# A change to a kernel

A Trainium2 kernel in raw Bass. Each change is traced through the code before it is run; then its result is given, and at the end why.

## The inputs

The reference program's inputs, by name, type and shape:

~~~text
L0_attn_x: float32 [16, 256, 128]
L0_attn_Wq: float32 [128, 128]
L0_attn_bq: float32 [128]
L0_attn_Wk: float32 [128, 128]
L0_attn_bk: float32 [128]
L0_attn_Wv: float32 [128, 128]
L0_attn_bv: float32 [128]
L0_attn_Wo: float32 [128, 128]
L0_attn_bo: float32 [128]
L0_ffn_norm1_w: float32 [128]
L0_ffn_norm2_w: float32 [128]
L0_ffn_wq: float32 [128, 128]
L0_ffn_wk: float32 [128, 128]
L0_ffn_wv: float32 [128, 128]
L0_ffn_wo: float32 [128, 128]
L0_ffn_router_w: float32 [128, 8]
L0_ffn_sh_gate: float32 [128, 256]
L0_ffn_sh_up: float32 [128, 256]
L0_ffn_sh_down: float32 [256, 128]
L0_ffn_e_gate: float32 [8, 128, 256]
L0_ffn_e_up: float32 [8, 128, 256]
L0_ffn_e_down: float32 [8, 256, 128]
L1_attn_W: float32 [400, 128]
L1_ffn_router_w: float32 [8, 128]
L1_ffn_router_b: float32 [8]
L1_ffn_experts_inter: float32 [7, 128, 512]
L1_ffn_experts_out: float32 [7, 512, 128]
~~~

## The kernel

This version passes the check below. Parts that the changes do not touch are left out, as marked.

~~~python
import functools
from collections import namedtuple
from contextlib import ExitStack
import concourse.bass as bass
from concourse import mybir
import numpy as np
F32 = mybir.dt.float32
F16 = mybir.dt.float16
BF16 = mybir.dt.bfloat16
I32 = mybir.dt.int32
U32 = mybir.dt.uint32
ALU = mybir.AluOpType
ACT = mybir.ActivationFunctionType
AX = mybir.AxisListType
ds = bass.ds
P = 128
NB, S, D = 16, 256, 128
NT = NB * S
NTILE = NT // P
# ... lines 20 to 22 left out
NE = 8
F0 = 256
F1 = 512
# ... lines 26 to 31 left out
C_IDENT = 0
# ... lines 33 to 35 left out
C_COL = C_AFTER + P
K_QUERY, K_KEY = 0, 1
# ... lines 38 to 68 left out
        self.eng, self.sem, self.per, self.b, self.k = eng, sem, per, b, 0
# ... lines 70 to 80 left out
class Choice:
# ... lines 82 to 93 left out
        self.two = sb("two", [P, NTILE], F32)
        self.gap = sb("gap", [P, NTILE], F32)
    def step(self, dve, lk, cst, part, k):
# ... lines 97 to 102 left out
        one, two, gap = self.one[:, part], self.two[:, part], self.gap[:, part]
# ... lines 104 to 148 left out
class Region:
    def __init__(self, nc, at, end):
        self.nc, self.at, self.end = nc, -(-at // 32) * 32, end
    def __call__(self, name, shape, dt):
        size = WIDTH[dt]
        for n in shape[1:]:
            size *= n
        tile = self.nc.alloc_sbuf_tensor_at(name, shape, dt, offset=self.at)
        self.at += -(-size // 32) * 32
        assert self.at <= self.end, (name, self.at, self.end)
        return tile
SOFT_STEPS = 2 * NB
SOFT_BYTES = 34 * 1024
WEIGHTED_BYTES = 12 * 6 * P * 4
# ... lines 163 to 171 left out
def soft_layers(nc, region, take, X, XB, cst, QK, Vx, weights, experts, split, arriving, loaded, w, cstb, dram):
# ... lines 173 to 175 left out
    with ExitStack() as ctx:
        def sb(name, shape, dt):
            return region(f"{name}S", shape, dt)
        def pb(name, shape, dt):
            return ctx.enter_context(nc.psum_tensor(f"{name}S", shape, dt))
        def sem(name):
            return take(f"{name}S")
# ... lines 183 to 190 left out
        half = sb("half", [P, 2, TC], F32)
# ... lines 192 to 198 left out
        PT = sb("PT", [P, NPT, TC * S], F32)
# ... lines 200 to 236 left out
        def bank(name):
# ... lines 238 to 286 left out
        def gpsimd(pool, guests):
            pool.memset(half[:], -0.5).then_inc(s_half, 1)
# ... lines 289 to 308 left out
            def residual(b):
                pool.wait_ge(s_pve, b + 1)
                pool.tensor_tensor(prs[:], pve[:], half[:, 0, :], ALU.pow).then_inc(s_prs, 1)
# ... lines 312 to 318 left out
                pool.tensor_tensor(xt, xt, tmp[:], ALU.add).then_inc(s_post, 1)
# ... lines 320 to 354 left out
        def turned_out(act, t):
            reach(act, full["YT"], t + 1)
            reach(act, full["PR"], t)
            act.activation(ynT[:], bank("YT")[:, 0:S], ACT.Copy).then_inc(free["YT"], 1)
# ... lines 359 to 363 left out
        def scalar(act, guests):
            def shifts(t, a):
# ... lines 366 to 368 left out
                act.activation(nm[:, a, :], bank(name)[0:8, 0:S], ACT.Copy, scale=-1.0).then_inc(free[name], 1)
            def turned_in(t):
                reach(act, full["T"], t + 1)
                reach(act, full["V"], t)
                act.activation(yT[:], bank("T")[:, 0:S], ACT.Copy).then_inc(free["T"], 1)
# ... lines 374 to 446 left out
        def take_out(dve, t):
# ... lines 448 to 454 left out
            else:
                dve.wait_ge(s_y, t + 1)
                xt = XB[:, b * TC:b * TC + TC, :]
                dve.tensor_tensor(xt, xt, ps, ALU.add).then_inc(free["PR"], 1)
# ... lines 459 to 464 left out
        def vector(dve, guests):
            def moments(t):
# ... lines 467 to 472 left out
                for c in range(TC):
                    dve.bn_stats(stats[:, c, :], rows_of(X, b)[c]).then_inc(s_ln, 1)
# ... lines 475 to 483 left out
            def low(t):
                dve.wait_ge(s_hi, t + 1)
                ps = bank("QK").rearrange("p (a s) -> p a s", a=2)
                if t < NB:
                    for k, name in enumerate(("bq", "bk")):
                        last = dve.scalar_tensor_tensor(HL[:, t % 3, 2 * k + 1, :], ps[:, k, :],
                                                        weights[0][name][:, 0:1], HL[:, t % 3, 2 * k, :],
                                                        ALU.add, ALU.subtract)
# ... lines 492 to 494 left out
            def post_moments(b):
# ... lines 496 to 502 left out
                dve.tensor_scalar(pve[:], pmv[:, :, 1], EPS_LN, None, ALU.add).then_inc(s_pve, 1)
            def largest(t, n):
# ... lines 505 to 508 left out
                at = 2 * (2 * (u % 2) + n % 2) + u // 2 % 2
                dve.tensor_reduce(mxs[:, u // 4, :, at], score_ps[:, n % 2, :].rearrange("p (c s) -> p c s", c=TC),
                                  AX.X, ALU.max).then_inc(s_max, 1)
# ... lines 512 to 530 left out
        ident = cst[:, C_IDENT:C_IDENT + P]
        def bank_free(pe, name, t):
            at = held_before(name, t)
            if at is not None:
                pe.wait_ge(free[at[0]], at[1] + 1)
        def turn_out(pe, t, a):
# ... lines 537 to 539 left out
            for c in range(TC):
                for k in range(2):
                    o = (c * 2 + k) * P
                    last = pe.transpose(bank(name)[:, o:o + P], OS[:, a, k, c * P:(c + 1) * P], ident)
            last.then_inc(full[name], 1)
        def out_turn(pe, t):
            bank_free(pe, "YT", t)
            pe.wait_ge(free["OTb"], t + 1)
            for c in range(TC):
                last = pe.transpose(bank("YT")[:, c * P:(c + 1) * P], yn[:, c, :], ident)
            last.then_inc(full["YT"], 1)
        def out_project(pe, t):
            bank_free(pe, "PR", t)
            pe.wait_ge(free["YT"], t + 1)
            for c in range(TC):
                last = pe.matmul(bank("PR")[:, c * D:(c + 1) * D], ynT[:, c * P:(c + 1) * P],
                                 weights[t // NB]["wo"][:], start=True, stop=True)
# ... lines 557 to 580 left out
        def tensor(pe, guests):
            def transposes(t):
# ... lines 583 to 586 left out
                for c in range(TC):
                    last = pe.transpose(bank("T")[:, c * P:(c + 1) * P], y[:, c, :], ident)
                last.then_inc(full["T"], 1)
            def project(t):
# ... lines 591 to 594 left out
                for k, name in enumerate(("wq", "wk")):
                    last = pe.matmul(bank("QK")[:, k * S:(k + 1) * S], weights[t // NB][name][:], yT[:],
                                     start=True, stop=True)
                last.then_inc(full["QK"], 1)
            def values(t):
                bank_free(pe, "V", t)
                for c in range(TC):
                    last = pe.matmul(bank("V")[:, c * D:(c + 1) * D], yT[:, c * P:(c + 1) * P],
                                     weights[t // NB]["wv"][:], start=True, stop=True)
                last.then_inc(full["V"], 1)
            def shift_rows(t, a):
# ... lines 606 to 608 left out
                for c in range(TC):
                    last = pe.transpose(bank(name)[0:8, c * P:(c + 1) * P], mxs[:, a, c, :], ident)
# ... lines 611 to 682 left out
def power_layer(nc, low, weighted_in, top, take, X, cst, cstb, QK, Vx, w, Y, chosen, router, bias, yd, wi, wo, gated, dram):
    NU, NE, NA, NW, WD, WU = H // 2, 4, 4, 12, 4 * P, 6 * P
# ... lines 685 to 687 left out
    with ExitStack() as ctx:
        def sb(name, shape, dt):
            region = weighted_in if name == "PT" else top if name in ("yn", "tmp", "YT") else low
            return region(f"{name}P", shape, dt)
        def pb(name, banks):
            return ctx.enter_context(nc.psum_tensor(f"{name}P", [P, banks, 512], F32))
        def sem(name):
            return take(f"{name}P")
# ... lines 696 to 700 left out
        half = sb("half", [P, TC], F32)
# ... lines 702 to 717 left out
        PT = sb("PT", [P, NW, WU], F32)
# ... lines 719 to 735 left out
        YT = sb("YT", [P, S], F32)
# ... lines 737 to 781 left out
        def bank(name, t=NB):
# ... lines 783 to 812 left out
        def batch_rows(t):
            return [X[:, t * TC + c, :] for c in range(TC)]
        def sync(sp):
# ... lines 816 to 830 left out
            rows = yd.rearrange("(t p) d -> p t d", p=P)
# ... lines 832 to 840 left out
            for t in STEPS:
# ... lines 842 to 845 left out
                if EXPERTS + 2 <= t < 2 * EXPERTS + 2:
                    e = t - EXPERTS - 2
                    sp.dma_start(wo[:, e, :, :], dram["L1_ffn_experts_out"][e].rearrange("(c f) d -> f c d", f=P))\
# ... lines 849 to 857 left out
        def fixed_rows(pool, k):
            if k == 0:
                pool.memset(half[:], -0.5).then_inc(s_zero, 1)
                pool.memset(eps[:, 0:1], EPS_POW).then_inc(s_zero, 1)
                pool.memset(eps[:, 1:2], EPS_LN).then_inc(s_zero, 1)
            elif k < 5:
                role, a = divmod(k - 1, 2)
                at = C_COL + (K_QUERY, K_KEY)[role]
                pool.tensor_copy(M[:, a, :, role, :], cst[:, at:at + 1].unsqueeze(2).to_broadcast([P, NG, S]))\
# ... lines 867 to 876 left out
        def guest_gpsimd(pool, what, t):
            if what == "fixed":
                fixed_rows(pool, t)
            elif what == "root":
# ... lines 881 to 883 left out
                pool.tensor_tensor(rs[:], ve[:], half[:], ALU.pow).then_inc(s_rs, 2)
            else:
                normalized(pool, t, int(what[-1]))
        def gpsimd(pool, guests):
# ... lines 888 to 893 left out
            def residual(t):
                pool.wait_ge(s_tmp, 2 * t + 2)
                xt = X[:, t * TC:t * TC + TC, :]
                pool.tensor_tensor(xt, xt, tmp[:], ALU.add).then_inc(s_post, 1)
# ... lines 898 to 913 left out
        def turned_in(act, t):
            reach(act, full["T"], t + 1)
            reach(act, full["V"], t)
            act.activation(yT[:], bank("T")[:, 0:S], ACT.Copy).then_inc(free["T"], 1)
        def high(act, t):
            reach(act, full["QK"], t + 1)
            act.activation(HL[:, t % 3, 0:3:2, :], bank("QK").rearrange("p (a s) -> p a s", a=2), ACT.Copy)\
               .then_inc(s_hi, 1)
        def first_part(act, t):
            reach(act, full["CS"], t + 1)
            reach(act, s_m, 96 * t)
            act.activation(parts[:, 0, :], bank("CS", t)[0:H, 0:S], ACT.Copy).then_inc(s_part, 1)
        def guest_scalar(act, what, t):
            wide = bank("V").rearrange("p (c s) -> p c s", c=TC)
# ... lines 928 to 944 left out
            elif what == "CS":
                act.wait_ge(full["CS"], t + 1)
                act.activation(fac[:, t, :, :], bank("CS", t)[:, S:S + 2 * H].rearrange("p (a h) -> p a h", a=2),
# ... lines 948 to 952 left out
        def scalar(act, guests):
            def values(t):
                reach(act, full["V"], t + 1)
                reach(act, free["V"], t)
                wide = bank("V").rearrange("p (c s) -> p c s", c=TC)
# ... lines 958 to 978 left out
            def factors(t):
                reach(act, full["CS"], t + 1)
                reach(act, s_yn, t - 2)
                act.activation(fac[:, t % 3, :, :], bank("CS")[:, S:S + 2 * H].rearrange("p (a h) -> p a h", a=2),
# ... lines 983 to 995 left out
            def route_turned(t):
                act.wait_ge(full["RT"], t + 1)
                reach(act, full["RL"], t)
                act.activation(YT[:], bank("RT")[:, 0:S], ACT.Copy).then_inc(free["RT"], 1)
# ... lines 1000 to 1058 left out
        def low_parts(dve, t):
            dve.wait_ge(s_hi, t + 1)
            dve.tensor_tensor(HL[:, t % 3, 1:4:2, :], bank("QK").rearrange("p (a s) -> p a s", a=2),
                              HL[:, t % 3, 0:3:2, :], ALU.subtract).then_inc(free["QK"], 1)
        def decay_rows(dve, t):
            dve.wait_ge(s_part, t + 1)
            reach(dve, s_m, 96 * t)
            dve.tensor_tensor(rest[:], bank("CS", t)[0:H, 0:S], parts[:, 0, :], ALU.subtract).then_inc(free["CS"], 1)
# ... lines 1067 to 1070 left out
        def guest_vector(dve, what, t):
            if what == "moments":
                moments(dve, t)
                dve.wait_ge(s_ln, 4 * t + 4)
                dve.tensor_scalar(ve[:], mv[:, :, 1], EPS_LN, None, ALU.add).then_inc(s_ve, 1)
# ... lines 1076 to 1084 left out
        def vector(dve, guests):
            def log_gates(t):
                dve.wait_ge(s_ge, 4 * t + 4)
                reach(dve, full["CS"], t)
                x = bank("V").rearrange("p (c s) -> p c s", c=TC)[:, :, D:D + H]
# ... lines 1090 to 1103 left out
            def turned(name):
                return bank(name).rearrange("p (h r) -> p h r", r=32)
# ... lines 1106 to 1120 left out
            def normalize_late(t):
                dve.wait_ge(full["OT1"], t + 1)
                dve.wait_ge(free["OT2"], t + 1)
                dve.tensor_tensor(far[:], turned("OT1")[:, :, 0:DH + 1], far[:], ALU.add).then_inc(free["OT1"], 1)
# ... lines 1125 to 1154 left out
            def take_logits(t):
                dve.wait_ge(full["RL"], t + 1)
                dve.tensor_tensor(chosen.logits[:, t * TC:t * TC + TC, :],
                                  bank("RL")[:, S:S + TC * 8].rearrange("p (c e) -> p c e", c=TC),
                                  bias[:].unsqueeze(1).to_broadcast([P, TC, 8]), ALU.add).then_inc(free["RL"], 1)
# ... lines 1160 to 1207 left out
        ident = cst[:, C_IDENT:C_IDENT + P]
        def transposes(pe, t):
            pe.wait_ge(s_y, 2 * t + 2)
            for c in range(TC):
                last = pe.transpose(bank("T")[:, c * P:(c + 1) * P], y[:, c, :], ident)
            last.then_inc(full["T"], 1)
        def project(pe, t):
            pe.wait_ge(free["T"], t + 1)
            for k, name in enumerate(("wq", "wk")):
                last = pe.matmul(bank("QK")[:, k * S:(k + 1) * S], w[name][:], yT[:], start=True, stop=True)
            last.then_inc(full["QK"], 1)
        def values_in(pe, t):
            for c in range(TC):
                last = pe.matmul(bank("V")[:, c * S:c * S + D + H], yT[:, c * P:(c + 1) * P], w["wv"][:],
                                 start=True, stop=True)
            last.then_inc(full["V"], 1)
        def cumulate(pe, t):
            pe.wait_ge(s_lg if t < EARLY_CS else free["V"], t + 1)
            pe.matmul(bank("CS", t)[0:H, 0:S], lg[:, 0, :], cst[:, C_TRI:C_TRI + S], start=True, stop=False)
            pe.matmul(bank("CS", t)[0:H, P:S], lg[:, 1, :], cst[:, C_TRI:C_TRI + P], start=False, stop=True)
            heads = [lg[:, c, :].rearrange("p (j a k) -> p a j k", j=NJ, a=2) for c in range(TC)]
            pe.matmul(bank("CS", t)[:, S:S + H], cst[:, C_AFTER:C_AFTER + P], heads[0], start=True, stop=True)
            pe.matmul(bank("CS", t)[:, S + H:S + 2 * H], cst[:, C_TRI:C_TRI + P], heads[1], start=True, stop=True)\
              .then_inc(full["CS"], 1)
        def bank_free(pe, name, t):
            at = held_before(name, t)
            if at is not None:
                pe.wait_ge(free[at[0]], at[1] + 1)
# ... lines 1236 to 1247 left out
        def tensor(pe, guests):
            def turn_out(t, a):
                name = f"OT{a}"
                pe.wait_ge(s_os, NG * t + NG)
                for g in range(NG):
                    last = pe.transpose(bank(name)[:, g * P:(g + 1) * P], OS[:, t % 2, a, g, :], ident)
                last.then_inc(full[name], 1)
            def route_turn(t):
                pe.wait_ge(s_Y, t + 1)
                for c in range(TC):
                    last = pe.transpose(bank("RT")[:, c * P:(c + 1) * P], Y[:, t * TC + c, :], ident)
                last.then_inc(full["RT"], 1)
            def route_score(t):
                pe.wait_ge(free["RT"], t + 1)
                for c in range(TC):
                    last = pe.matmul(bank("RL")[:, S + c * 8:S + c * 8 + 8], YT[:, c * P:(c + 1) * P], router[:],
# ... lines 1264 to 1378 left out
def load_weights(nc, region, take, cst, arriving, X, QK, Vx, w, weights, dram):
    with ExitStack() as ctx:
        def sem(name):
            return take(name)
        names = ["wq0", "wk0", "wv0", "wo0", "wq2", "wk2", "wv2"]
        rows = region("rows", [P, len(names), D], F32)
        gates = region("gates", [H + NE, D], F32)
        bias_v = region("bias_v", [P, 1], F32)
        bias_o = region("bias_o", [1, D], F32)
        bias_r = region("bias_r", [1, NE], F32)
        spread_v = region("spread_v", [P, P], F32)
        ones = region("ones", [NJ, NG, S], F16)
# ... lines 1391 to 1399 left out
        def sync(sp):
# ... lines 1401 to 1403 left out
            for k, (at, to) in enumerate(zip(arriving.CHUNKS, arriving.CHUNKS[1:])):
                sp.dma_start(X[:, at:to, :], xt[:, at:to, :]).then_inc(arriving.s_x[k], 16)
# ... lines 1406 to 1410 left out
            sp.dma_start(weights[1]["wo"][:], dram["L0_ffn_wo"]).then_inc(arriving.s_flat, 16)
# ... lines 1412 to 1437 left out
        def bias_tensor(pe):
            pe.wait_ge(s_spread, 1)
            pe.matmul(turned[:, 0, 0:D], spread_v[:], weights[0]["wo"][:], start=True, stop=False)
# ... lines 1441 to 1444 left out
        def vector(dve):
            for k, name in enumerate(("wq", "wk", "wv", "wo")):
# ... lines 1447 to 1468 left out
def route(nc, region, cst, chosen, idx_in, idx_out, pick, noop, yd, od):
    T, LATE, BY_ACT, QUAD = NTILE, slice(NTILE - 2 * TC, NTILE), 17, NTILE // 4
    with ExitStack() as ctx:
        take = semaphores(nc, ctx)
        def sb(name, shape, dt=F32):
            return region(f"t{name}1", shape, dt)
        def sem(name):
            return take(f"t{name}1")
        sel, m, one, two, mask = chosen.sel, chosen.m, chosen.one, chosen.two, chosen.mask
# ... lines 1478 to 1497 left out
        both = sb("both", [P, 2, T, NE])
        at = sb("at", [P, 2 * T])
# ... lines 1500 to 1515 left out
        def _(dve):
# ... lines 1517 to 1527 left out
            lk(dve.tensor_reduce(at[:], both[:].rearrange("p c t e -> p (c t) e"), AX.X, ALU.add))
            lk(dve.tensor_copy(whole[:], at[:]))
# ... lines 1530 to 1547 left out
            lk(dve.tensor_tensor(two[:], sel[:, 1, :, NE - 1], m[:, 1, :], ALU.mult))
            lk(dve.tensor_tensor(noop[:], one[:], two[:], ALU.add))
            dve.wait_ge(s_p, 2)
            lk(dve.tensor_copy(who[:].rearrange("p a n -> p (a n)"), ps[:, 1, 0:2 * NSLOT]))
            lk(dve.tensor_scalar(empty[:], who[:, 0, :], 0.0, cst[:, C_TRASH:C_TRASH + 1], ALU.is_equal, ALU.mult),
               dve.tensor_scalar(late[:], who[:, 0, :], T + 0.5, -float(NT), ALU.is_gt, ALU.mult),
               dve.tensor_scalar(pick[:, :, 0], who[:, 0, :], T + 0.5, None, ALU.is_lt),
               dve.tensor_scalar(pick[:, :, 1], who[:, 0, :], T + 0.5, None, ALU.is_gt),
               dve.scalar_tensor_tensor(number[:], who[:, 0, :], float(P), who[:, 1, :], ALU.mult, ALU.add))
            lk(dve.scalar_tensor_tensor(to[:, 0, :], number[:], -float(P), empty[:], ALU.add, ALU.add))
            lk(dve.tensor_tensor(to[:, 1, :], to[:, 0, :], late[:], ALU.add))
            lk(dve.tensor_copy(idx_out[:], to[:, 0, :]),
               dve.tensor_scalar(idx_in[:], to[:, 1, :], float(NT - 1), None, ALU.min))
        @block.gpsimd
        def _(pool):
# ... lines 1563 to 1567 left out
            for a in range(2):
                pool.tensor_tensor(pair[:, :, a, :], fours[:, :, a, 0, :], fours[:, :, a, 1, :], ALU.add).then_inc(s_made, 1)
            pool.wait_ge(s_made, 5)
            pool.tensor_tensor(quad[:], pair[:, :, 0, :], pair[:, :, 1, :], ALU.add).then_inc(s_made, 1)
# ... lines 1572 to 1596 left out
        def _(sp):
# ... lines 1598 to 1602 left out
            sp.dma_start(yd.rearrange("(t p) d -> p t d", p=P)[:, :, D:D + 2], weight[:]).then_inc(s_clear, 16)
# ... lines 1604 to 1640 left out
CAP = NT // NE
NSLOT = CAP * (NE - 1) // P
Gated = namedtuple("Gated", "gpsimd scalar vector tensor head_gpsimd head_scalar head_vector head_tensor "
                   "drain_gpsimd drain_scalar drain_vector drain_tensor turn_ps "
                   "s_route s_sg s_prod s_hid s_down s_acc routed")
def gated_layer(nc, region, take, X, XB, cst, cstb, split, norm, router, soft):
    NBLK, TB, EX, FC = 8, 4, NE + 1, F0 // P
    NQ = EX * FC
    PARTS = ((0, 0), (0, 1), (1, 0))
    NSG, NPROD, NHID = 3, 4, 4
    STEPS, UNITS, EXPERTS = range(NBLK), NBLK * NQ, NBLK * EX
    with ExitStack() as ctx:
        def sb(name, shape, dt=F32):
            return region(f"g{name}", shape, dt)
        def sem(name):
            return take(f"g{name}")
        gate_w, up_w = (split[:, k, :, :].rearrange("p l (e f) -> p l e f", e=EX) for k in range(2))
        down_w = split[:, 2, :, :].rearrange("p l (e c d) -> p l e c d", e=EX, c=FC)
# ... lines 1659 to 1675 left out
        two = sb("two", [P, TB])
# ... lines 1677 to 1680 left out
        hid = sb("hid", [P, NHID, 2, FC, 512], F16)
# ... lines 1682 to 1686 left out
        half = sb("half", [P, TB])
        tmp = sb("tmp", [P, TB, D])
        turn_ps = ctx.enter_context(nc.psum_tensor("gturn_ps", [P, 512], F32))
# ... lines 1690 to 1697 left out
        s_turn = sem("s_turn")
# ... lines 1699 to 1714 left out
        s_res = sem("s_res")
# ... lines 1716 to 1721 left out
        def unit(n):
            return n // FC % EX, n % FC
        def in_root(pool, t):
            pool.wait_ge(s_ive, t + 1)
            reach(pool, s_y, t)
            pool.tensor_tensor(irs[:], ive[:], half[:], ALU.pow).then_inc(s_irs, 1)
        def head_gpsimd(pool):
            pool.memset(half[:], -0.5).then_inc(s_half, 1)
            pool.wait_ge(s_half, 1)
            in_root(pool, 0)
        def out_root(pool, t):
            pool.wait_ge(s_ve, t + 1)
            reach(pool, s_res, t)
            pool.tensor_tensor(rs[:], ve[:], half[:], ALU.pow).then_inc(s_rs, 1)
        def low(pool, n):
            e, c = unit(n)
            pool.wait_ge(s_high, n + 1)
            pool.tensor_tensor(hid[:, n // FC % NHID, 1, c, :], prod[:, n % NPROD, :], hid[:, n // FC % NHID, 0, c, :],
# ... lines 1740 to 1756 left out
        ident = cst[:, C_IDENT:C_IDENT + P]
        def turn(pe, t):
# ... lines 1759 to 1762 left out
            for c in range(TB):
                last = pe.transpose(turn_ps[:, c * P:(c + 1) * P], y[:, c, :], ident)
            last.then_inc(s_turn, 1)
        def score(pe, t):
            pe.wait_ge(s_lo, t + 1)
            for c in range(TB):
                for k, (lw, lh) in enumerate(PARTS):
                    last = pe.matmul(turn_ps[:, c * NE:(c + 1) * NE], hT[:, t % 2, lh, c * P:(c + 1) * P],
# ... lines 1771 to 1779 left out
        def down(pe, x):
            pe.wait_ge(s_hid, FC * (x + 1))
# ... lines 1782 to 1784 left out
            for t in range(TB):
                for c in range(FC):
                    for k, (lh, lw) in enumerate(PARTS):
                        last = pe.matmul(down_ps[:, x % 2, t * D:(t + 1) * D],
                                         hid[:, x % NHID, lh, c, t * P:(t + 1) * P], down_w[:, lw, x % EX, c, :],
                                         start=(c == 0 and k == 0), stop=(c == FC - 1 and k == 2))
# ... lines 1791 to 1793 left out
        def tensor(pe, guests):
# ... lines 1795 to 1814 left out
            for t in STEPS:
                for q in range(NQ):
# ... lines 1817 to 1820 left out
                    if n % FC == 1 and n // FC >= 2:
                        down(pe, n // FC - 2)
# ... lines 1823 to 1827 left out
        def scaled(act, t):
            act.wait_ge(s_irs, t + 1)
            reach(act, s_turn, t)
# ... lines 1831 to 1833 left out
        def turned(act, t):
            if t == 0:
                act.wait_ge(soft.s_late, 8)
            act.wait_ge(s_turn, t + 1)
            reach(act, s_up, NQ * (t - 1))
            act.activation(hT[:, t % 2, 0, :], turn_ps[:], ACT.Copy, scale=norm[:, 0:1]).then_inc(s_hi, 1)
# ... lines 1840 to 1849 left out
        def high(act, n):
            e, c = unit(n)
            act.wait_ge(s_prod, n + 1)
            reach(act, s_down, n // FC - NHID + 1)
            act.activation(hid[:, n // FC % NHID, 0, c, :], prod[:, n % NPROD, :], ACT.Copy).then_inc(s_high, 1)
        def drain_scalar(act):
            high(act, UNITS - 1)
        def scalar(act, guests):
            def tanh_of_spread(t):
                act.wait_ge(s_route, ROUTE * t + SPREAD_OF)
                act.activation(two[:], one[:], ACT.Tanh, scale=0.5).then_inc(s_tanh, 1)
# ... lines 1861 to 1885 left out
        def in_moments(dve, t, parts=(0, 1)):
# ... lines 1887 to 1890 left out
            if 1 in parts:
# ... lines 1892 to 1894 left out
                dve.scalar_tensor_tensor(ive[:], isq[:], EPS_RMS, imv[:, :, 1], ALU.add, ALU.add).then_inc(s_ive, 1)
        def in_low(dve, t):
            dve.wait_ge(s_hi, t + 1)
            dve.scalar_tensor_tensor(hT[:, t % 2, 1, :], turn_ps[:], norm[:, 0:1], hT[:, t % 2, 0, :],
                                     ALU.mult, ALU.subtract).then_inc(s_lo, 1)
        def route(dve, t, part):
            pri = cst[:, C_PRI:C_PRI + NE].unsqueeze(1).to_broadcast(c8)
            lk = Link(dve, s_route, ROUTE, t)
            if part == 0:
                dve.wait_ge(s_logits, t + 1)
                lk(dve.tensor_scalar(lg[:].rearrange("p c e -> p (c e)"), turn_ps[:, 0:TB * NE], 1.0 / LIFT, None,
                                     ALU.mult))
                lk(dve.tensor_reduce(m[:, 0, :], lg[:], AX.X, ALU.max))
                lk(dve.tensor_tensor(pr[:], lg[:], wide(m[:, 0, :]), ALU.subtract))
                lk(dve.tensor_scalar(sc[:], pr[:], 0.0, None, ALU.is_equal))
            elif part == 1:
                lk.skip_to(4)
                lk(dve.tensor_tensor(sc[:], sc[:], pri, ALU.mult))
                lk(dve.tensor_reduce(two[:], sc[:], AX.X, ALU.max))
                lk(dve.tensor_tensor(sel[:, 0, :, :], sc[:], wide(two[:]), ALU.is_equal))
                lk(dve.scalar_tensor_tensor(p2[:].rearrange("p t e -> p (t e)"),
                                            sel[:, 0, :, :].rearrange("p t e -> p (t e)"), MASKED,
                                            pr[:].rearrange("p t e -> p (t e)"), ALU.mult, ALU.add))
                lk(dve.tensor_reduce(m[:, 1, :], p2[:], AX.X, ALU.max))
            elif part == 2:
# ... lines 1920 to 1922 left out
                lk(dve.tensor_reduce(two[:], sc[:], AX.X, ALU.max))
                lk(dve.tensor_tensor(sel[:, 1, :, :], sc[:], wide(two[:]), ALU.is_equal))
            elif part == 3:
                dve.wait_ge(s_tanh, 2 * t + 1)
                lk.skip_to(13)
                lk(dve.tensor_scalar(odds[:], th[:], -1.0, 1.0, ALU.mult, ALU.add))
                lk(dve.reciprocal(odds[:], odds[:]))
                lk(dve.tensor_scalar(odds[:], odds[:], 2.0, -1.0, ALU.mult, ALU.add))
                lk(dve.tensor_tensor(sc[:], odds[:], sel[:, 1, :, :], ALU.mult))
                lk(dve.tensor_reduce(total[:], odds[:], AX.X, ALU.add))
            elif part == 4:
                lk.skip_to(18)
                lk(dve.tensor_reduce(one[:], sc[:], AX.X, ALU.add))
                lk(dve.tensor_scalar(one[:], one[:], -1.0, 1.0, ALU.mult, ALU.add))
                lk(dve.reciprocal(total[:], total[:]))
                lk(dve.tensor_tensor(one[:], one[:], total[:], ALU.mult))
            else:
# ... lines 1940 to 1943 left out
                lk(dve.tensor_scalar(m[:, 0, :], two[:], half_of, half_of, ALU.mult, ALU.add))
                lk(dve.tensor_scalar(m[:, 1, :], two[:], -half_of, half_of, ALU.mult, ALU.add))
                lk(dve.tensor_tensor(sc[:], sel[:, 0, :, :], wide(m[:, 0, :]), ALU.mult))
                lk(dve.tensor_tensor(p2[:], sel[:, 1, :, :], wide(m[:, 1, :]), ALU.mult))
                lk(dve.tensor_tensor(comb[:, t % 2, :, :], sc[:], p2[:], ALU.add))
# ... lines 1949 to 1956 left out
        def add(dve, x):
# ... lines 1958 to 1960 left out
            if which == 2:
                reach(dve, s_res, b)
            for t in range(TB):
# ... lines 1964 to 1966 left out
                last = dve.scalar_tensor_tensor(acc[:, x % 3, t, :], d, by, before, ALU.mult, ALU.add)
            last.then_inc(s_acc, 1)
        def norm_moments(dve, t):
# ... lines 1970 to 1974 left out
            dve.tensor_scalar(ve[:], mv[:, :, 1], EPS_LN, None, ALU.add).then_inc(s_ve, 1)
        def norm_apply(dve, t, pieces=range(TB)):
# ... lines 1977 to 1983 left out
            xt = X[:, t * TB:t * TB + TB, :]
            dve.tensor_tensor(xt, xt, tmp[:], ALU.add).then_inc(s_res, 1)
        def drain_vector(dve, k):
            if k < 3:
                add(dve, EXPERTS - 3 + k)
# ... lines 1989 to 1992 left out
        def vector(dve, guests):
# ... lines 1994 to 1998 left out
            for t in STEPS:
                for q in range(NQ):
# ... lines 2001 to 2006 left out
                    if n % FC == 0 and n // FC >= 3:
                        add(dve, n // FC - 3)
# ... lines 2009 to 2017 left out
                        route(dve, t + 1, 0)
                    if 13 < q < 18 and has(t + 1) and t + 1 > 0:
                        route(dve, t + 1, q - 13)
                    if q == 2 and has(t) and t > 0:
                        route(dve, t, 5)
                    guests.get((t, q), nobody)()
        return Gated(gpsimd, scalar, vector, tensor, head_gpsimd, head_scalar, head_vector, head_tensor,
# ... lines 2025 to 2031 stand in the diff
        def sb(name, shape, dt=F32):
            return region(f"c{name}", shape, dt)
        def sem(name):
# ... lines 2035 to 2061 stand in the diff
        s_sum = sem("s_sum")
        s_rs = sem("s_rs")
        s_x = sem("s_x")
        s_nm = sem("s_nm")
        s_f = sem("s_f")
        s_n = sem("s_n")
        s_out = sem("s_out")
# ... lines 2069 to 2076 stand in the diff
                    sp.dma_start(got[:, c, n * TB:(n + 1) * TB, :], rows[c, :, n * TB:(n + 1) * TB, :])\
                      .then_inc(s_got[n], 16)
            ot = out.rearrange("b (c p) d -> p (b c) d", p=P)
            for n in range(NBLK):
                sp.wait_ge(s_x, n + 1)
                sp.dma_start(ot[:, TB * n:TB * n + TB, :], X[:, TB * n:TB * n + TB, :]).then_inc(s_out, 16)
            sp.wait_ge(s_out, 16 * NBLK)
        @block.gpsimd
# ... lines 2085 to 2126 stand in the diff
                for c in range(FC):
                    if e >= 1:
                        pe.wait_ge(s_hid, FC * (e - 1) + c + 1)
                    pe.matmul(hid_ps[:, c, :], wi[:, e, c * P:(c + 1) * P], xT[:, e % 2, :], start=True, stop=True)\
# ... lines 2131 to 2143 stand in the diff
            turn(0)
            for e in range(NX):
                up(e)
                if e + 1 < NX:
                    turn(e + 1)
                if e >= 1:
                    down(e - 1)
            down(NX - 1)
            def passed(n):
# ... lines 2153 to 2159 stand in the diff
                pe.wait_ge(s_got[n], 32)
                for c in range(2):
                    part = got[:, c, TB * n:TB * n + TB, :].rearrange("p t d -> p (t d)")
                    last = pe.matmul(ps[:, n, :], ident, part, start=False, stop=(c == 1))
                last.then_inc(s_sum, 1)
            pe.wait_ge(s_xT, NX)
# ... lines 2166 to 2172 stand in the diff
        @block.scalar
        def _(act):
            for e in range(NX):
                act.wait_ge(s_turn, e + 1)
                if e >= 2:
                    act.wait_ge(s_hp, FC * (e - 1))
                act.activation(xT[:, e % 2, :], turn_ps[:, e % 2, :], ACT.Copy).then_inc(s_xT, 1)
# ... lines 2180 to 2186 stand in the diff
                act.wait_ge(s_n, 2 * TB * (n + 1))
                if n >= 1:
                    act.wait_ge(s_rs, 2 * n)
                act.activation(lv[:], mv[:, part, 1], ACT.Ln, bias=eps[:, 0:1]).then_inc(s_rs, 1)
                act.wait_ge(s_rs, 2 * n + 1)
                act.activation(rs[:, part], lv[:], ACT.Exp, scale=-0.5).then_inc(s_rs, 1)
            def apply(n):
                act.wait_ge(s_nm, n + 1)
# ... lines 2195 to 2197 left out
                                          scale=rs[:, a:a + 1])
                last.then_inc(s_f, 1)
            act.wait_ge(s_ready, 1)
            for n in range(NBLK):
                root(n)
                if n >= 1:
                    apply(n - 1)
            apply(NBLK - 1)
# ... lines 2206 to 2227 stand in the diff
            slot_weights(0)
            for e in range(NX):
                if e + 1 < NX:
                    slot_weights(e + 1)
                scale(e)
                pass_through(e)
            def shift(n):
                dve.wait_ge(s_rs, 2 * n + 2)
# ... lines 2236 to 2248 left out
def build(nc, dram, out):
    with ExitStack() as ctx:
        def sb(name, shape, dt):
            return ctx.enter_context(nc.sbuf_tensor(name, shape, dt))
        X = sb("X", [P, NTILE, D], F32)
# ... lines 2254 to 2259 left out
        for n in range(3):
            a = {"wq": sb(f"wq_{n}", [P, D], F32), "wk": sb(f"wk_{n}", [P, D], F32),
                 "wv": sb(f"wv_{n}", [P, D + (H if n == 2 else 0)], F32)}
            if n < 2:
                a["wo"] = sb(f"wo_{n}", [P, D], F32)
# ... lines 2265 to 2270 left out
        with ExitStack() as c1:
            take = semaphores(nc, c1)
            region = Region(nc, nc.sbuf_base, nc.sbuf_usable_end)
            first = region.at
            split = region("split", [P, 3, 2, (NE + 1) * F0], F16)
            arriving = Arriving(region, take)
            front = region.at
            experts = region("experts", [P, 3, NE + 1, F0], F32)
            back = region.at + SOFT_BYTES
            load = load_weights(nc, Region(nc, back, region.end), take, cst, arriving, X, QK, Vx, w, weights, dram)
            soft = soft_layers(nc, region, take, X, XB, cst, QK, Vx, weights, experts, split, arriving, load, w, cstb,
                               dram)
            assert region.at <= back
            after_soft = Region(nc, back, region.end)
            gated = gated_layer(nc, after_soft, take, X, XB, cst, cstb, split, w["norm2"], w["router0"], soft)
            over_split = Region(nc, first, front)
            wi = over_split("wi", [P, NE - 1, F1], F32)
            wo = over_split("wo", [P, NE - 1, F1 // P, D], F32)
            weighted_in = Region(nc, back, back + WEIGHTED_BYTES)
            chosen = Choice(Region(nc, weighted_in.end, region.end))
            yd = nc.dram_tensor("tokens", [NT, D + 2], F32).ap()
            od = nc.dram_tensor("expert_outputs", [2 * NT + P, D], F32).ap()
            power = power_layer(nc, Region(nc, front, back), weighted_in, Region(nc, after_soft.at, region.end), take, X,
                                cst, cstb, QK, Vx, weights[2], XB, chosen, w["router1"], w["bias1"], yd, wi, wo, gated,
# ... lines 2295 to 2356 left out
                soft.tensor(pe, guests)
                gated.tensor(pe, {(6, 14): guest("T", 0), (6, 16): guest("QK", 0), (7, 1): guest("V", 0),
                                  (7, 3): guest("T", 1), (7, 4): guest("QK", 1), (7, 6): guest("V", 1),
                                  (7, 12): guest("CS", 0), (7, 15): guest("CS", 1)})
                power.tensor(pe, {(-1, 7): lambda: gated.drain_tensor(pe, 0), (0, 1): lambda: gated.drain_tensor(pe, 1)})
        region = Region(nc, front, back + WEIGHTED_BYTES)
        idx_in = region("idx_in", [P, NSLOT], U32)
        idx_out = region("idx_out", [P, NSLOT], U32)
# ... lines 2365 to 2371 stand in the diff
    import concourse.bacc as _bacc
    from concourse import mybir as _mybir
    from concourse.bass_utils import run_bass_kernel_spmd as _run
    nc = _bacc.Bacc("TRN2", target_bir_lowering=False, num_devices=1)
    arrays, dram = {}, {}
    for name, a in list(inputs.items()) + [("constants", constant_table())]:
        a = _np.ascontiguousarray(a)
        arrays[f"in_{name}_dram"] = a
# ... lines 2380 to 2384 left out
~~~

## The check

Each version is built for the chip and then run in the instruction-level simulator with its race detector on. The run must end, and the outputs must be finite and agree with the reference within bounds. A version can fail by a data race, a semaphore race, a deadlock, NaN or inf, wrong values, a read of memory that it has not written, or a refusal by the build. The simulator fills memory that was never written with NaN and refuses most reads of bytes that still belong to an earlier tile. The race detector takes semaphore waits and drains, with what follows from them, as order. Queue order serves between TensorE's matmuls and transposes, except in the row-tile case below; on another engine it does not order a compute instruction's write after an earlier compute instruction's read, whatever the distance. It also counts as data races, when nothing orders them, two engines on one PSUM bank and 32-partition quadrant, reads included; two matmuls from different row tiles of one tiling mode into one bank and quadrant; and two Pool instructions in which different Q7 cores both read or both write the same 16 partitions, the cores being counted from each operand's start partition. A wait on an engine's compute instruction covers its earlier compute instructions. Most reads of SBUF or PSUM bytes last written under another tensor's name are refused, padding included.

## Change 1, to the kernel above

~~~diff
--- before.py
+++ after.py
@@ -2025,7 +2025,7 @@
                      drain_gpsimd, drain_scalar, drain_vector, drain_tensor, turn_ps,
                      s_route, s_sg, s_prod, s_hid, s_down, s_acc, ROUTE * (NBLK - 1) + 1)
 def capped_mixture(nc, region, idx_in, idx_out, pick, noop, xe, Y, X, cst, cstb, wi, wo, out, yd, od):
-    NX, TB, FC = NE - 1, CAP // P, F1 // P
+    NX, TB, FC, AHEAD = NE - 1, CAP // P, F1 // P, 5
     NBLK = NTILE // TB
     with ExitStack() as ctx:
         take = semaphores(nc, ctx)
@@ -2035,27 +2035,30 @@
             return take(f"c{name}")
         xT = sb("xT", [P, 2, CAP])
         hid = sb("hid", [P, 2, FC, CAP])
-        res = sb("res", [P, 2, TB, D])
+        res = sb("res", [P, NX, TB, D])
         got = sb("got", [P, 2, NTILE, D])
         stats = sb("stats", [P, NTILE, 6])
         mv = sb("mv", [P, NTILE, 2])
         rs = sb("rs", [P, NTILE])
         nm = sb("nm", [P, NTILE])
         two = sb("two", [P, TB, 2])
-        slot_w = sb("slot_w", [P, 2, TB])
+        slot_w = sb("slot_w", [P, NX, TB])
         lv = sb("lv", [P, TB])
         eps = sb("eps", [P, 1])
         ps = ctx.enter_context(nc.psum_tensor("cps", [P, 8, 512], F32))
         turn_ps, hid_ps, out_ps = ps[:, 0:2, :], ps[:, 2:6, :], ps[:, 6:8, :]
+        def out_tile(e, t):
+            bank = t // 2 if e == NX - 1 else e % 2
+            return out_ps[:, bank, t * D:(t + 1) * D]
         s_ready = sem("s_ready")
-        s_xe = [sem(f"s_xe{k}") for k in range(3)]
+        s_xe = [sem(f"s_xe{e}") for e in range(NX)]
         s_turn = sem("s_turn")
         s_xT = sem("s_xT")
         s_hp = sem("s_hp")
         s_hid = sem("s_hid")
         s_op = sem("s_op")
         s_res = sem("s_res")
-        s_sent = [sem(f"s_sent{k}") for k in range(2)]
+        s_sent = sem("s_sent")
         s_got = [sem(f"s_got{k}") for k in range(NBLK)]
         s_pass = sem("s_pass")
         s_two = sem("s_two")
@@ -2069,8 +2072,7 @@
         block = ctx.enter_context(nc.Block())
         @block.sync
         def _(sp):
-            sp.wait_ge(s_sent[0], 16 * TB * 4)
-            sp.wait_ge(s_sent[1], 16 * TB * 3)
+            sp.wait_ge(s_sent, 16 * TB * NX)
             rows = od[0:2 * NT, :].rearrange("(c t p) d -> c p t d", c=2, p=P)
             for n in range(NBLK):
                 for c in range(2):
@@ -2085,42 +2087,38 @@
         def _(pool):
             pool.memset(eps[:], EPS_LN).then_inc(s_ready, 1)
             def gather(e):
-                if e >= 3:
-                    pool.wait_ge(s_turn, e - 2)
-                    pool.wait_ge(s_two, 2 * (e - 3) + 1)
                 for c in range(TB):
                     t = e * TB + c
-                    pool.indirect_dma_start(xe[:, e % 3, c, :], None, yd,
-                                            bass.IndirectOffsetOnAxis(ap=idx_in[:, t:t + 1], axis=0)).then_inc(s_xe[e % 3], 16)
+                    pool.indirect_dma_start(xe[:, e, c, :], None, yd,
+                                            bass.IndirectOffsetOnAxis(ap=idx_in[:, t:t + 1], axis=0)).then_inc(s_xe[e], 16)
             def scatter(e):
-                pool.wait_ge(s_res, e + 1)
                 for c in range(TB):
                     t = e * TB + c
+                    pool.wait_ge(s_res, t + 1)
                     pool.indirect_dma_start(od, bass.IndirectOffsetOnAxis(ap=idx_out[:, t:t + 1], axis=0),
-                                            res[:, e % 2, c, :], None)\
-                        .then_inc(s_sent[e % 2], 16)
+                                            res[:, e, c, :], None)\
+                        .then_inc(s_sent, 16)
             def residual(n):
                 pool.wait_ge(s_f, n + 1)
                 part = slice(TB * n, TB * n + TB)
                 pool.tensor_tensor(X[:, part, :], X[:, part, :], Y[:, part, :], ALU.add).then_inc(s_x, 1)
-            gather(0)
-            gather(1)
-            gather(2)
+            for e in range(AHEAD):
+                gather(e)
             for e in range(NX):
-                if e + 3 < NX:
-                    gather(e + 3)
                 scatter(e)
+                if e + AHEAD < NX:
+                    gather(e + AHEAD)
             for n in range(NBLK):
                 residual(n)
         @block.tensor
         def _(pe):
             ident = cst[:, C_IDENT:C_IDENT + P]
             def turn(e):
-                pe.wait_ge(s_xe[e % 3], 16 * TB * (e // 3 + 1))
+                pe.wait_ge(s_xe[e], 16 * TB)
                 if e >= 2:
                     pe.wait_ge(s_xT, e - 1)
                 for c in range(TB):
-                    last = pe.transpose(turn_ps[:, e % 2, c * P:(c + 1) * P], xe[:, e % 3, c, 0:D], ident)
+                    last = pe.transpose(turn_ps[:, e % 2, c * P:(c + 1) * P], xe[:, e, c, 0:D], ident)
                 last.then_inc(s_turn, 1)
             def up(e):
                 pe.wait_ge(s_xT, e + 1)
@@ -2131,13 +2129,16 @@
                       .then_inc(s_hp, 1)
             def down(e):
                 pe.wait_ge(s_hid, FC * (e + 1))
-                if e >= 2:
-                    pe.wait_ge(s_res, e - 1)
-                for t in range(TB):
-                    for c in range(FC):
-                        last = pe.matmul(out_ps[:, e % 2, t * D:(t + 1) * D], hid[:, e % 2, c, t * P:(t + 1) * P],
-                                         wo[:, e, c, :], start=(c == 0), stop=(c == FC - 1))
-                last.then_inc(s_op, 1)
+                for half in range(2):
+                    if half == 0 and e >= 2:
+                        pe.wait_ge(s_res, TB * (e - 1))
+                    if half == 1 and e == NX - 1:
+                        pe.wait_ge(s_res, TB * e)
+                    for t in range(2 * half, 2 * half + 2):
+                        for c in range(FC):
+                            last = pe.matmul(out_tile(e, t), hid[:, e % 2, c, t * P:(t + 1) * P],
+                                             wo[:, e, c, :], start=(c == 0), stop=(c == FC - 1))
+                    last.then_inc(s_op, 1)
             for _ in range(24):
                 pe.matmul(hid_ps[:, 0, :], cstb[:, 0:P], cstb[:, P:2 * P].unsqueeze(1).to_broadcast([P, 4, P]),
                           start=True, stop=True)
@@ -2153,7 +2154,7 @@
                 if 2 <= n < 6:
                     pe.wait_ge(s_hid, FC * (NX - 1) + n - 1)
                 if n >= 6:
-                    pe.wait_ge(s_res, NX - 1 if n % 2 != (NX - 1) % 2 else NX)
+                    pe.wait_ge(s_res, TB * NX)
                 part = Y[:, TB * n:TB * n + TB, :].rearrange("p t d -> p (t d)")
                 pe.matmul(ps[:, n, :], ident, part, start=True, stop=False)
             def gathered(n):
@@ -2166,7 +2167,7 @@
             pe.wait_ge(s_pass, NTILE)
             for n in range(NBLK):
                 if n == NBLK // 2:
-                    pe.wait_ge(s_sent[0], 16 * TB * 4)
+                    pe.wait_ge(s_sent, 16 * TB * NX)
                 passed(n)
             for n in range(NBLK):
                 gathered(n)
@@ -2180,7 +2181,7 @@
                 for c in range(FC):
                     act.wait_ge(s_hp, FC * e + c + 1)
                     if e >= 2:
-                        act.wait_ge(s_op, e - 1)
+                        act.wait_ge(s_op, 2 * (e - 1))
                     act.activation(hid[:, e % 2, c, :], hid_ps[:, c, :], ACT.Relu).then_inc(s_hid, 1)
             def root(n):
                 part = slice(TB * n, TB * n + TB)
@@ -2206,22 +2207,19 @@
         @block.vector
         def _(dve):
             def slot_weights(e):
-                dve.wait_ge(s_xe[e % 3], 16 * TB * (e // 3 + 1))
+                dve.wait_ge(s_xe[e], 16 * TB)
                 if e >= 1:
                     dve.wait_ge(s_two, 2 * e)
-                dve.tensor_tensor(two[:], xe[:, e % 3, :, D:D + 2], pick[:, TB * e:TB * e + TB, :], ALU.mult)\
+                dve.tensor_tensor(two[:], xe[:, e, :, D:D + 2], pick[:, TB * e:TB * e + TB, :], ALU.mult)\
                    .then_inc(s_two, 1)
                 dve.wait_ge(s_two, 2 * e + 1)
-                dve.tensor_reduce(slot_w[:, e % 2, :], two[:], AX.X, ALU.add).then_inc(s_two, 1)
+                dve.tensor_reduce(slot_w[:, e, :], two[:], AX.X, ALU.add).then_inc(s_two, 1)
             def scale(e):
-                dve.wait_ge(s_op, e + 1)
                 dve.wait_ge(s_two, 2 * e + 2)
-                if e >= 2:
-                    dve.wait_ge(s_sent[e % 2], 16 * TB * (e // 2))
                 for c in range(TB):
-                    last = dve.tensor_scalar(res[:, e % 2, c, :], out_ps[:, e % 2, c * D:(c + 1) * D],
-                                             slot_w[:, e % 2, c:c + 1], None, ALU.mult)
-                last.then_inc(s_res, 1)
+                    dve.wait_ge(s_op, 2 * e + 1 + (c // 2 if e == NX - 1 else 1))
+                    dve.tensor_scalar(res[:, e, c, :], out_tile(e, c), slot_w[:, e, c:c + 1], None, ALU.mult)\
+                       .then_inc(s_res, 1)
             def pass_through(e):
                 for t in range(5 * e, min(NTILE, 5 * e + 5)):
                     dve.tensor_scalar(Y[:, t, :], Y[:, t, :], noop[:, t:t + 1], None, ALU.mult).then_inc(s_pass, 1)
@@ -2365,7 +2363,8 @@
         pick = region("pick", [P, NSLOT, 2], F32)
         noop = region("noop", [P, NTILE], F32)
         route(nc, Region(nc, region.at, region.end), cst, chosen, idx_in, idx_out, pick, noop, yd, od)
-        xe = region("xe", [P, 3, CAP // P, D + 2], F32)
+        region = Region(nc, region.at, nc.sbuf_usable_end)
+        xe = region("xe", [P, NE - 1, CAP // P, D + 2], F32)
         capped_mixture(nc, region, idx_in, idx_out, pick, noop, xe, XB, X, cst, cstb, wi, wo, out, yd, od)
 def kernel(**inputs):
     import numpy as _np
~~~

### Trace

1. Hunks in order.
 - Constants: `AHEAD` = 5. CAP = 4096/8 = 512, so TB = 4, FC = 4, NX = 7, NTILE = 32, NBLK = 8.
 - Allocation: `res` and `slot_w` get one slot per expert. `out_tile` maps expert 6 to bank `t // 2` of `out_ps`. `s_xe` becomes seven semaphores and `s_sent` one.
 - Sync: one wait on `s_sent`.
 - Pool: gathers lose their waits, scatters wait per tile, the loop order changes.
 - Tensor: `turn` indexes by e; `down` is split in halves with two `s_op` increments; the waits in `passed` and before it change.
 - Scalar: the `s_op` wait doubles.
 - Vector: `slot_weights` and `scale` are reindexed, and `s_res` counts tiles.
 - Build: `xe` grows to seven experts, in a region that ends at `nc.sbuf_usable_end`.

2. Space: do the larger tiles fit, and do they hit something live? `xe` is 7·4·130·4 = 14560 bytes, `xT` 4096, `hid` 16384, `res` 14336, `got` 32768. The four index/pick tiles take 608, and the small tiles about 1.5 KiB. The sum is about 84.3 KB from `front`. The old end was `back + WEIGHTED_BYTES`, at least 27648 + 34816 + 36864 = 99328 bytes beyond `front`. The tiles therefore stay below even the old end, so `chosen` is not reached, and `wi`/`wo` lie below `front`.

3. Do these bytes still carry route's data when first read? `xe` is filled by `indirect_dma_start(xe[:, e, c, :], ...)`, all D+2 columns, before `turn` and `slot_weights` read it after `s_xe[e]`. `res[:, e, c, :]` is written by `scale` before its scatter. `slot_w[:, e, :]` is written by the reduce before `scale`. Every new slot has its writer under its own name. The larger `xe` covers more of what route used, and the exit of route's block is in unprinted lines. `gather(0)` already reads the `yd` columns that route writes, with no wait of its own here, in both versions. So the printed change adds no new dependence on that exit beyond a wider overlay.

4. Gathers: can dropping `s_turn` and `s_two` let a gather overwrite a slot in use? Slot e of seven is written once, for e = 0..6, so there is no second write. `s_xe[e]` receives 4 DMAs × 16 = 64, and `16 * TB` = 64 is the full count. The DMA page of the Trainium skill warns that partial counts say nothing about which data has landed; here every wait is for the total, and no later DMA adds to that semaphore. That holds for PE and for DVE.

5. Scatters: `pool.wait_ge(s_res, t + 1)` with t = 4e + c. `scale` increments once per tile in order: e = 0 gives 1..4, e = 3 gives 13..16, e = 6 gives 25..28. Scatter t thus follows the write of `res[:, e, c, :]`. Since `res` has seven slots, the reuse of a `res` slot that the removed `s_sent` wait in `scale` protected no longer exists. `s_sent` ends at 28·16 = 448, and both waiters ask `16 * TB * NX` = 448, so no subset of scatters can satisfy them.

6. Do scatters now collide in `od`? Empty slots take the per-partition `C_TRASH` offset, so two scatters could name one trash row. The old code ordered scatter e before e + 2 through the removed wait, though not e against e + 1, nor the four within one e. Rows read back are `od[0:2 * NT, :]`, which presumably exclude trash rows; the table is not printed. This leaves a small doubt rather than a finding, since the same pairs within one e were already unordered.

7. Order and cycles. Pool: gathers 0–4, scatter 0, gather 5, scatter 1, gather 6, scatters 2–6. PE: turn 0, up 0, turn 1, up 1, turn 2, down 0, up 2, turn 3, down 1, up 3, turn 4, down 2, up 4, turn 5, down 3, up 5, turn 6, down 4, up 6, down 5, down 6.
 - `turn(5)` needs gather 5, hence `s_res` ≥ 4, hence `scale(0)`, which needs down 0: earlier on PE.
 - `turn(6)` needs scatter 1 issued, hence `scale(1)` after down 1: earlier.
 - On DVE, `slot_weights(5)` precedes `scale(4)` and needs only `scale(0)`; `slot_weights(6)` precedes `scale(5)` and needs only `scale(1)`.
 No cycle forms.

8. PSUM banks of `down`. For e < 6 both halves write bank `e % 2` of `out_ps`.
 - e = 2: wait `s_res` ≥ 4, so `scale(0)` has left that bank.
 - e = 5: `s_res` ≥ 16, so `scale(3)` has left physical bank 7.
 - e = 6, half 0: tiles 0, 1 into physical bank 6, wait 20, so `scale(4)` is done there; `scale(5)` may still read bank 7, a different bank.
 - e = 6, half 1: tiles 2, 3 into bank 7, wait `TB * e` = 24, so `scale(5)` is done.
 `start=(c == 0)` clears the bits of the bank, but each tile's four-matmul group is closed before the next begins, so finished columns keep their data.

9. DVE against PE. For e < 6, `2 * e + 1 + 1` = 2e + 2 means both halves are done. For e = 6, c = 0, 1 wait for 13 and read bank 6 while PE may write bank 7; c = 2, 3 wait for 14. The conditional is inside parentheses, so precedence is as intended. `out_tile(6, 2)` reads bank 7 columns 256..383, where half 1 wrote. Matmuls complete in program order, so the increment on `last` covers its half.

10. Scalar: `act.wait_ge(s_op, 2 * (e - 1))`. For e = 2 that is 2, down 0 complete; for e = 6 it is 10, down 4 complete. `hid[:, e % 2, ...]` is then free. A missed doubling would have released early, and this one is doubled.

11. The tail: `passed(6)` and `passed(7)` wait `s_res` ≥ 28, covering every DVE read of banks 6 and 7. Banks 2–5 keep `s_hid` 25..28. At n = 4 PE waits 448, which needs only scatters of finished `scale` results; PE has issued all downs by then. `s_pass` reaches 32 over 7 × 5 capped trips.

12. DVE neighbours: `two` is rewritten only after `s_two` ≥ 2e, the previous reduce. `scale` reads `slot_w[:, e, :]` after 2e + 2. All operands start at partition 0, with one PSUM input and a `[P, 1]` scalar in SBUF, which is legal. Unprinted lines of the vector block might name an old count; nothing printed suggests it. Three semaphores more is small.

13. Weighing: no fault was followed to the end. The riskiest new access is expert 6's split over two banks, closed by `pe.wait_ge(s_res, TB * e)` before half 1 and by the wait for 13 or 14 in `scale`. Small doubts remain about trash rows and unprinted lines. The forecast is a pass.

Verdict before the run: it passes the check (chance of passing: 89 in 100).

### Result

The version passed the check. It also gave the right result on a Trainium2 chip.

## Why change 1 passed

A near version failed with a data race:

~~~text
PsumBankConflict: PSUM bank conflict (core 0): DVE READ(cps) and the earlier PE WRITE(cps) both use PSUM bank 6, partitions 0-31, and nothing orders them: the earlier instruction is PE instruction #9278 and engine DVE is only synchronized with PE instructions through #9268.
Prior Instruction I-26327 :  PE Matmult out=[dt.float32@cps_set+3456:[[4096, 128], [1, 128]]] in=[dt.float32@wo_112_set+128:[[3584, 128], [1, 128]], dt.float32@chid_25994_set+896:[[4096, 128], [1, 128]]] start_tensor_calc=False stop_tensor_calc=False tile_size=(128, 128) tile_position=(0, 0) 
[cut]
~~~

From that version to this one (the hunks that bear on the fault; 2 others are left out):

~~~diff
--- before.py
+++ after.py
@@ -2048,4 +2048,7 @@
         ps = ctx.enter_context(nc.psum_tensor("cps", [P, 8, 512], F32))
         turn_ps, hid_ps, out_ps = ps[:, 0:2, :], ps[:, 2:6, :], ps[:, 6:8, :]
+        def out_tile(e, t):
+            bank = t // 2 if e == NX - 1 else e % 2
+            return out_ps[:, bank, t * D:(t + 1) * D]
         s_ready = sem("s_ready")
         s_xe = [sem(f"s_xe{e}") for e in range(NX)]
@@ -2127,10 +2130,13 @@
             def down(e):
                 pe.wait_ge(s_hid, FC * (e + 1))
-                for t in range(TB):
-                    if e >= 2:
-                        pe.wait_ge(s_res, TB * (e - 2) + t + 1)
-                    for c in range(FC):
-                        last = pe.matmul(out_ps[:, e % 2, t * D:(t + 1) * D], hid[:, e % 2, c, t * P:(t + 1) * P],
-                                         wo[:, e, c, :], start=(c == 0), stop=(c == FC - 1))
+                for half in range(2):
+                    if half == 0 and e >= 2:
+                        pe.wait_ge(s_res, TB * (e - 1))
+                    if half == 1 and e == NX - 1:
+                        pe.wait_ge(s_res, TB * e)
+                    for t in range(2 * half, 2 * half + 2):
+                        for c in range(FC):
+                            last = pe.matmul(out_tile(e, t), hid[:, e % 2, c, t * P:(t + 1) * P],
+                                             wo[:, e, c, :], start=(c == 0), stop=(c == FC - 1))
                     last.then_inc(s_op, 1)
             for _ in range(24):
@@ -2212,7 +2218,7 @@
                 dve.wait_ge(s_two, 2 * e + 2)
                 for c in range(TB):
-                    dve.wait_ge(s_op, TB * e + c + 1)
-                    dve.tensor_scalar(res[:, e, c, :], out_ps[:, e % 2, c * D:(c + 1) * D],
-                                      slot_w[:, e, c:c + 1], None, ALU.mult).then_inc(s_res, 1)
+                    dve.wait_ge(s_op, 2 * e + 1 + (c // 2 if e == NX - 1 else 1))
+                    dve.tensor_scalar(res[:, e, c, :], out_tile(e, c), slot_w[:, e, c:c + 1], None, ALU.mult)\
+                       .then_inc(s_res, 1)
             def pass_through(e):
                 for t in range(5 * e, min(NTILE, 5 * e + 5)):
~~~

It holds because DVE reads a PSUM bank only when no unordered PE write to that bank remains. For experts 0 to 5 all four tiles share bank `e % 2` of `out_ps`. There `dve.wait_ge(s_op, 2 * e + 1 + (c // 2 if e == NX - 1 else 1))` gives 2e + 2, so both halves are finished before the first read. Only expert 6 overlaps, and `out_tile` puts its halves in different banks, with waits of 13 and 14. Going back, `pe.wait_ge(s_res, TB * (e - 1))` and `pe.wait_ge(s_res, TB * e)` hold PE until the bank's earlier reads are done.

The near version counted tiles: `dve.wait_ge(s_op, TB * e + c + 1)` let DVE read tile c while PE still wrote a later tile of that bank. Its message fits. The offset 3456 is 6·512 + 384, so bank 6, tile 3. The operand offsets `wo` +128 and `hid` +896 give expert 0, c = 1. DVE was ordered only through #9268, and the write is #9278. The message does not print the read; it is likely one of expert 0's earlier tiles.

The deciding rule, from the message and the PSUM page of the Trainium skill, is that the conflict is per bank and quadrant, not per column. That page measures a TensorE write against a VectorE read as an error on trn2. The near version on a chip: not run.

The trace in hindsight. The forecast was right. Steps 8 and 9 decided it: both halves are awaited for experts below 6, and expert 6's halves lie in separate banks with waits 20, 24, 13 and 14. Recounted against the code, the 84.3 KB sum, the 448 total, the PE and Pool orders and the `s_hid` values 25 to 28 agree. 

Step 6 rested on the unprinted constant table and on a presumption about trash rows; steps 3 and 12 left unprinted lines open. The run reported no fault from any of these, and the chip's output was right. That does not show that two scatters never name one trash row.

To carry over. When a completion count is made finer so that VectorE may start reading a matmul's output sooner, check at each wait value whether TensorE can still be writing any column of the same PSUM bank and quadrant; disjoint columns do not help.
